# Attention phase: the joint q/k/v ring load is split into a q/k load and a v load, with their own semaphores, lead and reuse waits

A Trainium2 kernel in raw Bass, reviewed for correctness before it was run.

## The reference

~~~python
import numpy as np
import jax
import jax.numpy as jnp
def _softmax(x, axis=-1):
    return jax.nn.softmax(x, axis=axis)
def _gelu(x):
    return jax.nn.gelu(x, approximate=True)
def _silu(x):
    return jax.nn.silu(x)
def _sigmoid(x):
    return jax.nn.sigmoid(x)
def _layernorm(x, axis=-1, eps=1e-05):
    m = jnp.mean(x, axis=axis, keepdims=True)
    v = jnp.var(x, axis=axis, keepdims=True)
    return (x - m) / jnp.sqrt(v + eps)
def _scatter_add(tgt, idx, src, axis=0):
    return tgt.at[idx].add(src)
def _segment_sum(src, seg, n):
    return jax.ops.segment_sum(src, seg, n)
kernel_name = 'mk_macaron_d1_jaxref_r4_484ca6'
def setup_inputs(seed: int=0):
    np.random.seed(seed)
    _w = jnp.asarray
    def _L0_attn_setup():
        import jax, jax.numpy as jnp
        import numpy as np
        B, T, D = (4, 512, 256)
        H = 4
        K = D // H
        V = D // H
        M = 64
        GATE_LOGIT_NORMALIZER = 8.0
        NORM_EPS = 1e-05
        def _swish(x):
            return x * jax.nn.sigmoid(x)
        def _gsa_recurrence(q, k, v, s, g, scale):
            b, t, h, dk = q.shape
            dv = v.shape[-1]
            m = s.shape[-1]
            def step(carry, inp):
                hk, hv = carry
                q_t, k_t, v_t, s_t, g_t = inp
                ge = jnp.exp(g_t)
                hk = hk * ge[:, :, None, :] + k_t[..., :, None] * s_t[..., None, :]
                logits = jnp.einsum('bhk,bhkm->bhm', q_t * scale, hk)
                p = jax.nn.softmax(logits, axis=-1)
                hv = hv * ge[..., :, None] + s_t[..., :, None] * v_t[..., None, :]
                o_t = jnp.einsum('bhm,bhmv->bhv', p, hv)
                return ((hk, hv), o_t)
            init = (jnp.zeros((b, h, dk, m), q.dtype), jnp.zeros((b, h, m, dv), q.dtype))
            xs = tuple((jnp.moveaxis(a, 1, 0) for a in (q, k, v, s, g)))
            _, o = jax.lax.scan(step, init, xs)
            return jnp.moveaxis(o, 0, 1)
        key = jax.random.key(seed)
        ks = jax.random.split(key, 6)
        sc = lambda n: 1.0 / np.sqrt(n)
        return {'x': jax.random.normal(ks[0], (B, T, D), jnp.float32), 'Wq': jax.random.normal(ks[1], (D, H * K), jnp.float32) * sc(D), 'Wk': jax.random.normal(ks[2], (D, H * K), jnp.float32) * sc(D), 'Wv': jax.random.normal(ks[3], (D, H * V), jnp.float32) * sc(D), 'Wf': jax.random.normal(ks[4], (D, H * M), jnp.float32) * sc(D), 'g_norm_w': jnp.ones((V,), jnp.float32), 'Wo': jax.random.normal(ks[5], (H * V, D), jnp.float32) * sc(H * V)}
    _L0_attn_in = _L0_attn_setup()
    def _L0_ffn_setup():
        import jax, jax.numpy as jnp
        import numpy as np
        D_MODEL, D_FF, D2, DL = (256, 1024, 64, 64)
        D1 = D_FF // D2
        BATCH, SEQ = (2, 256)
        KERNEL_SCALE = D2 ** 0.5
        key = jax.random.key(seed)
        ks = jax.random.split(key, 7)
        xav = lambda k, shape, fan: jax.random.normal(k, shape, jnp.float32) * (2.0 / sum(fan)) ** 0.5
        x = jax.random.normal(ks[0], (BATCH, SEQ, D_MODEL), jnp.float32)
        m1 = xav(ks[1], (D_MODEL, DL), (D_MODEL, DL))
        m2 = xav(ks[2], (DL, D1, D2), (DL, D_FF))
        mb = jax.random.normal(ks[3], (D1, D2), jnp.float32)
        w1 = xav(ks[4], (D_MODEL, D1, D2), (D_MODEL, D_FF))
        w2 = xav(ks[5], (D2, D1, D_MODEL), (D_FF, D_MODEL)) * KERNEL_SCALE
        b2 = jax.random.normal(ks[6], (D_MODEL,), jnp.float32)
        return {'x': x, 'm1': m1, 'm2': m2, 'mb': mb, 'w1': w1, 'w2': w2, 'b2': b2}
    _L0_ffn_in = _L0_ffn_setup()
    _d = {'L0_attn_x': _L0_attn_in['x'], 'L0_attn_Wq': _L0_attn_in['Wq'], 'L0_attn_Wk': _L0_attn_in['Wk'], 'L0_attn_Wv': _L0_attn_in['Wv'], 'L0_attn_Wf': _L0_attn_in['Wf'], 'L0_attn_g_norm_w': _L0_attn_in['g_norm_w'], 'L0_attn_Wo': _L0_attn_in['Wo'], 'L0_ffn_m1': _L0_ffn_in['m1'], 'L0_ffn_m2': _L0_ffn_in['m2'], 'L0_ffn_mb': _L0_ffn_in['mb'], 'L0_ffn_w1': _L0_ffn_in['w1'], 'L0_ffn_w2': _L0_ffn_in['w2'], 'L0_ffn_b2': _L0_ffn_in['b2']}
    _x0 = _d['L0_attn_x']
    _d['L0_attn_x'] = jax.random.normal(jax.random.fold_in(jax.random.key(seed), 1), (32, 512, 256), dtype=_x0.dtype)
    del _x0
    return _d
def reference(L0_attn_x, L0_attn_Wq, L0_attn_Wk, L0_attn_Wv, L0_attn_Wf, L0_attn_g_norm_w, L0_attn_Wo, L0_ffn_m1, L0_ffn_m2, L0_ffn_mb, L0_ffn_w1, L0_ffn_w2, L0_ffn_b2):
    def _L0_attn_ref(x, Wq, Wk, Wv, Wf, g_norm_w, Wo):
        import jax, jax.numpy as jnp
        import numpy as np
        B, T, D = (4, 512, 256)
        H = 4
        K = D // H
        V = D // H
        M = 64
        GATE_LOGIT_NORMALIZER = 8.0
        NORM_EPS = 1e-05
        def _swish(x):
            return x * jax.nn.sigmoid(x)
        def _gsa_recurrence(q, k, v, s, g, scale):
            b, t, h, dk = q.shape
            dv = v.shape[-1]
            m = s.shape[-1]
            def step(carry, inp):
                hk, hv = carry
                q_t, k_t, v_t, s_t, g_t = inp
                ge = jnp.exp(g_t)
                hk = hk * ge[:, :, None, :] + k_t[..., :, None] * s_t[..., None, :]
                logits = jnp.einsum('bhk,bhkm->bhm', q_t * scale, hk)
                p = jax.nn.softmax(logits, axis=-1)
                hv = hv * ge[..., :, None] + s_t[..., :, None] * v_t[..., None, :]
                o_t = jnp.einsum('bhm,bhmv->bhv', p, hv)
                return ((hk, hv), o_t)
            init = (jnp.zeros((b, h, dk, m), q.dtype), jnp.zeros((b, h, m, dv), q.dtype))
            xs = tuple((jnp.moveaxis(a, 1, 0) for a in (q, k, v, s, g)))
            _, o = jax.lax.scan(step, init, xs)
            return jnp.moveaxis(o, 0, 1)
        b, t, d = x.shape
        q = _swish((x @ Wq).reshape(b, t, H, K))
        k = _swish((x @ Wk).reshape(b, t, H, K))
        v = (x @ Wv).reshape(b, t, H, V)
        f = jax.nn.log_sigmoid((x @ Wf).reshape(b, t, H, M)) / GATE_LOGIT_NORMALIZER
        s = 1.0 - jnp.exp(f)
        o = _gsa_recurrence(q, k, v, s, f, scale=K ** (-0.5))
        o = o * jax.lax.rsqrt(jnp.mean(o * o, axis=-1, keepdims=True) + NORM_EPS) * g_norm_w
        return o.reshape(b, t, H * V) @ Wo
    def _L0_ffn_ref(x, m1, m2, mb, w1, w2, b2):
        import jax, jax.numpy as jnp
        import numpy as np
        D_MODEL, D_FF, D2, DL = (256, 1024, 64, 64)
        D1 = D_FF // D2
        BATCH, SEQ = (2, 256)
        KERNEL_SCALE = D2 ** 0.5
        x_shape = x.shape
        xf = x.reshape(-1, x_shape[-1])
        d1 = w1.shape[1]
        lr = xf @ m1
        mask_logits = jnp.einsum('bl,lxy->bxy', lr, m2) + mb
        quant_mask = jnp.argmax(mask_logits, axis=-1)
        w1p = jnp.transpose(w1, (1, 2, 0))
        w2p = jnp.transpose(w2, (1, 0, 2))
        j = jnp.arange(d1)[None, :]
        w = w1p[j, quant_mask]
        mid = jnp.einsum('ai,aji->aj', xf, w)
        relu = jax.nn.relu(mid)
        v = w2p[j, quant_mask]
        res = jnp.einsum('ai,aij->aj', relu, v) + b2
        return res.reshape(x_shape)
    x = L0_attn_x
    x = x + 0.5 * _L0_ffn_ref(_layernorm(x, axis=-1), L0_ffn_m1, L0_ffn_m2, L0_ffn_mb, L0_ffn_w1, L0_ffn_w2, L0_ffn_b2)
    x = x + _L0_attn_ref(_layernorm(x, axis=-1), L0_attn_Wq, L0_attn_Wk, L0_attn_Wv, L0_attn_Wf, L0_attn_g_norm_w, L0_attn_Wo)
    x = x + 0.5 * _L0_ffn_ref(_layernorm(x, axis=-1), L0_ffn_m1, L0_ffn_m2, L0_ffn_mb, L0_ffn_w1, L0_ffn_w2, L0_ffn_b2)
    return x
_drawn_inputs = setup_inputs
def setup_inputs(seed=0):
    import zlib
    import numpy as np
    out = dict(_drawn_inputs(seed))
    spreads = {'L0_attn_g_norm_w': (1.0, 0.2)}
    factors = {'L0_attn_Wq': 8.0, 'L0_attn_Wk': 8.0}
    for name, (base, spread) in spreads.items():
        noise = np.random.default_rng([zlib.crc32(name.encode()), seed]).standard_normal(out[name].shape)
        drawn = base * np.exp(spread * noise) if base else spread * noise
        out[name] = jnp.asarray(drawn.astype(out[name].dtype))
    for name, factor in factors.items():
        out[name] = (out[name] * factor).astype(out[name].dtype)
    return out
~~~

## The kernel before

This version passed the check below.

Parts that the change does not touch are left out, as marked.

~~~python
from contextlib import ExitStack
import concourse.bass as bass
from concourse import mybir
P = 128
BLOCK = 32
class Tile:
    def __init__(self, n0, base, tiles, i=None, unroll=2):
        self.n = n0 if i is None else i * unroll + n0
        self.row = self.n - base
        self.slot = n0 % 2
        self.half = n0 // 2 if i is None else i * (unroll // 2) + n0 // 2
        self.ring = n0 % 4
        self.chunk = (n0 - base) % 4
        self.quarter = n0 // 4 if i is None else i * (unroll // 4) + n0 // 4
        self.seq = (n0 - base) // 4 if i is None else i * (unroll // 4) + (n0 - base) // 4
        self.last = base + tiles
    def has(self, lag):
        return not isinstance(self.n, int) or 0 <= self.n - lag < self.last
def after(eng, sem, tile, lag=0):
    if tile.has(lag):
        eng.wait_ge(sem, tile.n + (1 - lag))
def after_dma(eng, sems, tile, lag=0):
    if tile.has(lag):
        eng.wait_ge(sems[tile.slot], tile.half * 16 + 16 * (1 - lag // 2))
def after_ring_dma(eng, sems, tile, lag=0):
    if tile.has(lag):
        back, ring = divmod(tile.ring - lag, 4)
        eng.wait_ge(sems[ring], tile.quarter * 16 + 16 * (1 + back))
def after_moves(eng, sems, tile, lag=0):
    if tile.has(lag):
        eng.wait_ge(sems[tile.slot], (tile.half * 16 + 16 * (1 - lag // 2)) * (P // BLOCK))
class Phase:
    def __init__(self, stages, tiles, base, unroll, longest_lag, starts_at, opening=None, closing=None):
        self.stages = [(*entry, 0)[:3] for entry in stages]
# ... lines 35 to 62 left out
def build(nc, a, out, tiles, d_model, d_ff, d2, d_low, heads):
    f32, f16, bf16 = mybir.dt.float32, mybir.dt.float16, mybir.dt.bfloat16
    ALU = mybir.AluOpType
    ACT = mybir.ActivationFunctionType
    AX = mybir.AxisListType
    KD = d_model // P
    KF = d_ff // P
    GROUPS = d_ff // d2
    BANK = 512
    EPS = 1e-5
    S_LOW = 64.0
    S_UP = 64.0
    S_DOWN = 16.0
    FFN_SCALE = 0.5 / (S_UP * S_DOWN)
    FLOOR = -3.0e38
    FAR_BELOW = -(2.0 ** 40)
    S_ATT = 64.0
    HD = d_model // heads
    PAIRS = d_model // P
    CHUNKS = 4
    GATE = 1.0 / 8.0
    QK_SCALE = float(HD) ** -0.5
    MIDDLE = P // 2
    ctx = ExitStack()
    with ctx:
        def sb(name, shape, dt=f32):
            return ctx.enter_context(nc.sbuf_tensor(name, shape, dt))
        def sem(name):
            return ctx.enter_context(nc.semaphore(name))
        def pair(name):
            return [sem(f"{name}0"), sem(f"{name}1")]
        def four(name):
            return [sem(f"{name}{r}") for r in range(4)]
        banks = ctx.enter_context(nc.psum_tensor("banks", [P, 8 * BANK], f32))
# ... lines 97 to 140 left out
        MASKS = 5 + P // HD
        masks_zeroed, masks_made, wo_scaled = sem("masks_zeroed"), sem("masks_made"), sem("wo_scaled")
        class Norm:
# ... lines 144 to 160 left out
            def load(self, sp, t, src_t):
                after(sp, self.centred, t, lag=2)
                sp.dma_start(self.x[:, t.slot], src_t[t.row]).then_inc(self.loaded[t.slot], 16)
            def stats(self, dve, t, made=None):
                after(dve, self.centred, t, lag=2)
# ... lines 166 to 212 left out
        with ExitStack() as staging:
            def st(name, shape, dt=f32):
                return staging.enter_context(nc.sbuf_tensor(name, shape, dt))
# ... lines 216 to 385 left out
        def ffn_phase(src, dst, base, starts_at, low_ps, res_ps, projected=None):
            src_t = src.rearrange("(t p) d -> t p d", p=P)
            dst_t = dst.rearrange("(t p) d -> t p d", p=P)
            UNROLL, LONGEST_LAG = (4 if projected is not None else 8), 4
            D = d_model
            PER_BANK = BANK // P
            logits_ps, mid_ps = bank(1, 2), [bank(3, 2), bank(5, 2)]
            xT_hl = norm.xT_hl
            in_first = projected is not None
            def is_first(t):
                return isinstance(t.n, int) and t.row == 0
            def on_sync(sp):
                def load_residual(t):
                    after(sp, out_made, t, lag=2)
                    sp.dma_start(x_res[:, t.slot], src_t[t.row]).then_inc(res_loaded[t.slot], 16)
                def store(t):
                    after(sp, out_made, t)
                    sp.dma_start(dst_t[t.row], x_out[:, t.slot]).then_inc(out_stored[t.slot], 16)
                def store_projected(t):
                    after(sp, vf_scaled, t)
                    after(sp, swish_made, t)
                    sp.dma_start(projected[t.row], qkvf_out[:, t.slot, 0:3]).then_inc(qkvf_stored[t.slot], 16)
                def store_gates(t):
                    after(sp, S["gate_low"], t)
                    sp.dma_start(gates_by_tile[t.row], gates_out[:, t.ring]).then_inc(gates_stored[t.ring], 16)
                def begin():
                    if not in_first:
# ... lines 413 to 422 left out
                if in_first:
                    stages = [(lambda t: norm.load(sp, t, src_t), 6), (first_only(load_low_rank_in, sp), 6),
                              (first_only(load_up, sp), 5),
                              (load_residual, 0), (store, -2),
                              (lambda t: norm.move_blocks(sp, t), 4), (first_only(load_down, sp), 3),
                              (first_only(load_projection(0, "Wq"), sp), 2), (first_only(load_projection(1, "Wk"), sp), 1),
# ... lines 429 to 432 left out
                else:
                    stages = [(lambda t: norm.load(sp, t, src_t), 6), (load_residual, 0), (store, -2),
                              (lambda t: norm.move_blocks(sp, t), 4)]
                return Phase(stages, tiles, base, UNROLL, LONGEST_LAG, starts_at, begin, finish_stores)
            def on_gpsimd(pool):
                def add_bias(t):
# ... lines 439 to 449 left out
                if in_first:
                    stages += [(lambda t: norm2.low(pool, t), -4), (lambda t: norm2.centre(pool, t), -2), (gate_low, -7),
                               (first_only(make_attention_consts, pool), 0)]
                    return Phase(stages, tiles, base, UNROLL, LONGEST_LAG, starts_at,
                                 lambda: make_ffn_consts(pool))
                return Phase(stages, tiles, base, UNROLL, LONGEST_LAG, starts_at)
            def on_scalar(act):
                def mid_high(t):
# ... lines 458 to 484 left out
                def gate_high(t):
                    after(act, S["gate_logsig"], t)
                    after_ring_dma(act, gates_stored, t, lag=4)
                    nc.scalar.activation(gates_out[:, t.ring, 1], logsig[:, t.slot], ACT.Exp, scale=GATE)
                    nc.scalar.activation(halves_of(gates_out[:, t.ring])[:, 0], logsig[:, t.slot], ACT.Copy
# ... lines 490 to 497 left out
                if in_first:
                    stages = [high, (first_only(round_up, act), 3), (lambda t: norm2.high(act, t, qk_projected), -4),
                              (mid_high, 0), (scale_vf, -5), (low_high, 2), (first_only(round_down, act), 2),
                              (swish, -5), (gate_softplus, -5), (gate_high, -6),
                              (first_only(round_attention, act), -4)]
                    return Phase(stages, tiles, base, UNROLL, LONGEST_LAG, starts_at,
                                 lambda: round_low_rank(act))
                return Phase([(low_high, 2), high, (mid_high, 0)], tiles, base, UNROLL, LONGEST_LAG, starts_at)
            def on_vector(dve):
                groups = runmax[:, :].rearrange("p (g d) -> p g d", g=GROUPS)
# ... lines 508 to 553 left out
                if in_first:
                    stages = [(finish, -2), (gate_logsig, -6), (lambda t: norm.stats(dve, t), 5),
# ... lines 556 to 561 left out
                              (first_only(scale_out_weights, dve), -3), (first_only(rest_of_attention, dve), -4)]
                    return Phase(stages, tiles, base, UNROLL, LONGEST_LAG, starts_at,
                                 lambda: set_ffn_consts(dve))
                stages = [(finish, -2), (lambda t: norm.stats(dve, t), 5), (low_low, 2), (first_max, 1),
                          (reached, 1), (lambda t: norm.aggregate(dve, t), 5),
                          (lambda t: norm.turn_blocks(dve, t), 4), (reject, 1), (mid_low, 0)]
                return Phase(stages, tiles, base, UNROLL, LONGEST_LAG, starts_at)
            def on_tensor(pe):
                def mask_logits(t):
# ... lines 571 to 588 left out
                def up(t):
# ... lines 590 to 592 left out
                    elif is_first(t):
                        pe.wait_ge(S["AB_masked"], tiles + 2)
                    elif isinstance(t.n, int) and t.row == 1 and not in_first:
                        pe.wait_ge(S["logit_made"], tiles)
                        pe.wait_ge(S["decay_col_made"], tiles // CHUNKS * (CHUNKS - 1))
# ... lines 598 to 666 left out
                else:
                    stages = [(mask_logits, 1), (low_rank, 2), (up, 0), (pick, 0), (down, -1)]
                return Phase(stages, tiles, base, UNROLL, LONGEST_LAG, starts_at)
            return on_sync, on_gpsimd, on_scalar, on_vector, on_tensor
        def attention_phase(src, projected, dst, starts_at):
            src_t = src.rearrange("(t p) d -> t p d", p=P)
            dst_t = dst.rearrange("(t p) d -> t p d", p=P)
            base, UNROLL, LONGEST_LAG = 0, 4, 6
            D = d_model
            fb = sb
            bank_G, bank_T, bank_state, bank_pair = bank(0), bank(1), bank(2), bank(3, 2)
            bank_logits, bank_PtT, bank_o = bank(5), bank(6), bank(7)
            L_ps, col_ps = bank_logits[:, 0:D], bank_logits[:, D:D + PAIRS]
            o_ps, out_ps = bank_o[:, 0:D], bank_o[:, D:2 * D]
            PtT_ps = bank_PtT[:, 0:D]
            G_ps, decay_ps = bank_G[:, 0:D], bank_G[:, D:2 * D]
            pair_ps = bank_pair[:, :].rearrange("p (z b c) -> p z b c", z=2, b=2)
            qkv = fb("qkv", [P, 4, 3, D])
            gates = fb("gates", [P, 4, 2, D])
            mixed = fb("mixed", [P, 4, 1, D])
            expG = fb("expG", [P, 4, D])
            expnG = fb("expnG", [P, 2, D])
            decay_rows = fb("decay_rows", [P, 4, D])
            decay_own = fb("decay_own", [P, 4, D])
            decay_col = fb("decay_col", [P, 4, PAIRS])
            St = fb("St", [P, 4, D])
            kT_StT = fb("kT_StT", [P, 4, 2, PAIRS, P])
            PtT = fb("PtT", [P, 2, PAIRS, P])
            masked = fb("masked", [P, 2, 2, 2, PAIRS * P])
            logit = fb("logit", [P, 2, D])
            minus_top = fb("minus_top", [P, 2, heads])
            prob = fb("prob", [P, 2, D])
            total = fb("total", [P, 2, heads])
            inv_total = fb("inv_total", [P, 2, heads])
            Pt = fb("Pt", [P, 2, D])
            state = fb("state", [P, 2, 2, PAIRS, P])
            state_sum = fb("state_sum", [P, 2, PAIRS, P])
            o_raw = fb("o_raw", [P, 2, D])
            o_sq = fb("o_sq", [P, 2, D])
            o_sum = fb("o_sum", [P, 2, heads])
            o_sum_eps = fb("o_sum_eps", [P, 2, heads])
            o_rms = fb("o_rms", [P, 2, heads])
            o_norm = fb("o_norm", [P, 2, D])
            o_blocks = fb("o_blocks", [P, 2, D])
            oT_32 = fb("oT_32", [P, 2, KD, P])
            oT = fb("oT", [P, 2, 2, KD, P], f16)
            o_moved = pair("o_moved")
            gates_loaded, mixed_loaded, qkv_loaded = four("gates_loaded"), four("mixed_loaded"), four("qkv_loaded")
            mixed_rows = gates_d[MIDDLE:tiles * P - MIDDLE].rearrange("(t p) n d -> t p n d", p=P)
            res_loaded, x_res, x_out = pair("att_res_loaded"), att_x_res, att_x_out
            def heads_of(ap):
                return ap.rearrange("p (h m) -> p h m", h=heads)
            def pairs_of(ap):
                return ap.rearrange("p (a c) -> p a c", a=PAIRS)
            def per_head(ap):
                return ap.rearrange("p (h a) -> p h a", a=1).broadcast_to([P, heads, HD])
            LATER = range(1, CHUNKS)
            EARLIER = range(0, CHUNKS - 1)
            def after_chunk(eng, sem, t, counted, lag=0):
                chunk = (t.chunk - lag) % CHUNKS
                if chunk in counted and t.has(lag):
                    seq = t.seq + (t.chunk - lag) // CHUNKS
                    eng.wait_ge(sem, seq * len(counted) + chunk - counted[0] + 1)
            def after_last_chunk(eng, sem, t, counted, lag):
                if (t.chunk - lag) % CHUNKS not in counted:
                    lag += 1
                after_chunk(eng, sem, t, counted, lag)
            def on_sync(sp):
                def load_gates(t):
                    after(sp, S["St_made"], t, lag=4)
                    sp.dma_start(gates[:, t.ring], gates_by_tile[t.row]).then_inc(gates_loaded[t.ring], 16)
                def load_mixed(t):
                    if t.chunk:
                        after_chunk(sp, S["decay_col_done"], t, LATER, lag=4)
                        sp.dma_start(mixed[:, t.ring], mixed_rows[t.row - 1, :, 0:1]
                                     ).then_inc(mixed_loaded[t.ring], 16)
                def load_qkv(t):
                    after(sp, S["o_done"], t, lag=4)
                    sp.dma_start(qkv[:, t.ring], projected[t.row]).then_inc(qkv_loaded[t.ring], 16)
                def load_residual(t):
                    after(sp, S["att_res_added"], t, lag=2)
                    sp.dma_start(x_res[:, t.slot], src_t[t.row]).then_inc(res_loaded[t.slot], 16)
                def store(t):
                    after(sp, S["att_res_added"], t)
                    sp.dma_start(dst_t[t.row], x_out[:, t.slot]).then_inc(att_stored[t.slot], 16)
                def move_o(t):
                    after(sp, S["o_turned"], t)
                    for b in range(P // BLOCK):
                        rows = slice(b * BLOCK, (b + 1) * BLOCK)
                        sp.dma_start(oT_32[:, t.slot, :, rows], o_blocks[rows, t.slot]).then_inc(o_moved[t.slot], 16)
                def begin():
                    for r in range(4):
                        sp.wait_ge(gates_stored[r], 16 * 8)
                    for s in range(2):
                        sp.wait_ge(qkvf_stored[s], 16 * 16)
                        sp.wait_ge(out_stored[s], 16 * 16)
                def finish_stores():
                    for s in range(2):
                        sp.wait_ge(att_stored[s], 16 * tiles // 2)
                return Phase([(load_residual, -4), (load_qkv, 2), (load_gates, 4), (load_mixed, 4), (store, -5),
                              (move_o, -3)],
                             tiles, base, UNROLL, LONGEST_LAG, starts_at, begin, finish_stores)
            def on_gpsimd(pool):
                def is_first(t):
                    return isinstance(t.n, int) and t.n == 0
                def own_decay(t):
                    if t.chunk:
                        after_chunk(pool, S["decay_rows_made"], t, LATER)
                        after_chunk(pool, S["Hk_made"], t, LATER, lag=4)
                        nc.gpsimd.tensor_tensor(
                            pairs_of(decay_own[:, t.ring]), pairs_of(decay_rows[:, t.ring]),
                            own_head[:, :].rearrange("p (a c) -> p a c", a=1).broadcast_to([P, PAIRS, P]),
                            ALU.mult).then_inc(S["decay_own_made"], 1)
                def weight(t):
                    after(pool, S["prob_made"], t)
                    after(pool, S["PtT_done"], t, lag=2)
                    nc.gpsimd.tensor_tensor(Pt[:, t.slot], prob[:, t.slot], expG[:, t.ring],
                                            ALU.mult).then_inc(S["Pt_made"], 1)
                def rms(t):
                    after(pool, S["o_sum_made"], t)
                    nc.gpsimd.tensor_tensor(o_sum_eps[:, t.slot], o_sum[:, t.slot],
                                            eps_sum_col[:, :].broadcast_to([P, heads]),
                                            ALU.add).then_inc(S["o_sum_eps_made"], 1)
                    after(pool, S["o_sum_eps_made"], t)
                    nc.gpsimd.tensor_tensor(o_rms[:, t.slot], o_sum_eps[:, t.slot],
                                            minus_half[:, :].broadcast_to([P, heads]),
                                            ALU.pow).then_inc(S["o_rms_made"], 1)
                    after(pool, S["o_rms_made"], t)
                    after(pool, S["o_turned"], t, lag=2)
                    nc.gpsimd.tensor_tensor(heads_of(o_norm[:, t.slot]), heads_of(o_raw[:, t.slot]),
                                            per_head(o_rms[:, t.slot]), ALU.mult).then_inc(S["o_norm_made"], 1)
                def o_low(t):
                    after(pool, S["o_high_made"], t)
                    nc.gpsimd.tensor_tensor(oT[:, t.slot, 1], oT_32[:, t.slot], oT[:, t.slot, 0], ALU.subtract
                                            ).then_inc(S["o_low_made"], 1)
                return Phase([(rms, -2), (weight, 0), (own_decay, 2), (o_low, -4)],
                             tiles, base, UNROLL, LONGEST_LAG, starts_at)
            def on_scalar(act):
                def exp_sums(t):
                    after(act, S["G_done"], t)
                    after(act, S["St_made"], t, lag=2)
                    nc.scalar.activation(expnG[:, t.slot], G_ps, ACT.Exp, scale=-1.0
                                         ).then_inc(S["expnG_made"], 1)
                    after(act, S["Pt_made"], t, lag=4)
                    nc.scalar.activation(expG[:, t.ring], G_ps, ACT.Exp).then_inc(S["expG_made"], 1)
                    if t.chunk:
                        after_chunk(act, S["decay_own_made"], t, LATER, lag=4)
# ... lines 814 to 835 left out
                def evacuate_PtT(t):
                    after(act, S["PtT_done"], t)
                    after(act, S["o_done"], t, lag=2)
                    nc.scalar.activation(PtT[:, t.slot], pairs_of(PtT_ps), ACT.Copy).then_inc(S["PtT_made"], 1)
                def square_sums(t):
# ... lines 841 to 847 left out
                def o_high(t):
                    after_moves(act, o_moved, t)
                    after(act, S["proj_done"], t, lag=2)
                    nc.scalar.activation(oT[:, t.slot, 0], oT_32[:, t.slot], ACT.Copy
                                         ).then_inc(S["o_high_made"], 1)
                return Phase([(evacuate_PtT, -1), (evacuate_T, 1), (square_sums, -2),
                               (softmax_exp, 0), (o_high, -4), (exp_sums, 2)],
                             tiles, base, UNROLL, LONGEST_LAG, starts_at)
            def on_vector(dve):
                def make_St(t):
                    after(dve, S["expnG_made"], t)
                    after_ring_dma(dve, gates_loaded, t)
                    after(dve, S["o_done"], t, lag=4)
                    nc.vector.scalar_tensor_tensor(St[:, t.ring], gates[:, t.ring, 1], 1.0, expnG[:, t.slot],
                                                   ALU.subtract, ALU.mult, reverse0=True
                                                   ).then_inc(S["St_made"], 1)
                def mask_AB(t):
# ... lines 865 to 871 left out
                    after(dve, S["L_done"], t, lag=2)
                    after(dve, S["o_done"], t, lag=4)
                    nc.vector.tensor_tensor(
                        masked[:, t.slot, :, which].rearrange("p z b (a t) -> p z (b a) t", a=PAIRS),
# ... lines 876 to 908 left out
                        after_chunk(dve, S["state_sum_made"], t, EARLIER, lag=1)
                        after(dve, S["L_done"], t, lag=2)
                        nc.vector.tensor_tensor(state[:, t.slot, 0], state_sum[:, 0],
                                                pairs_of(decay_own[:, t.ring]), ALU.mult
                                                ).then_inc(S["Hk_made"], 1)
                def decay_Hv(t):
                    if isinstance(t.n, int) and t.n == 0:
                        nc.vector.memset(state[:, :, 1], 0.0)
                    if t.chunk:
                        after_chunk(dve, S["decay_col_made"], t, LATER)
                        after_chunk(dve, S["state_sum_made"], t, EARLIER, lag=1)
                        after(dve, S["o_done"], t, lag=2)
                        for z in range(2):
                            own = slice(z * HD, (z + 1) * HD)
                            last = nc.vector.tensor_tensor(
                                state[own, t.slot, 1, :, own], state_sum[own, 1, :, own],
                                decay_col[own, t.ring].rearrange("p (a c) -> p a c", c=1).broadcast_to([HD, PAIRS, HD]),
                                ALU.mult)
                        last.then_inc(S["Hv_made"], 1)
                def divide_o(t):
                    after(dve, S["o_done"], t)
                    after(dve, S["inv_total_made"], t)
                    after(dve, S["o_norm_made"], t, lag=2)
                    nc.vector.tensor_tensor(heads_of(o_raw[:, t.slot]), heads_of(o_ps),
                                            per_head(inv_total[:, t.slot]), ALU.mult
                                            ).then_inc(S["o_raw_made"], 1)
                def turn_o(t):
                    after(dve, S["o_norm_made"], t)
                    after(dve, S["o_low_made"], t, lag=2)
                    nc.vector.transpose(o_blocks[:, t.slot], o_norm[:, t.slot]).then_inc(S["o_turned"], 1)
                def finish(t):
                    after(dve, S["proj_done"], t)
                    after_dma(dve, res_loaded, t)
                    after_dma(dve, att_stored, t, lag=2)
                    nc.vector.scalar_tensor_tensor(x_out[:, t.slot], out_ps, HD ** 0.5 / S_ATT,
                                                   x_res[:, t.slot], ALU.mult, ALU.add
                                                   ).then_inc(S["att_res_added"], 1)
                return Phase([(divide_o, -2), (decay_Hv, 0), (scale_logits, 0),
                               (mask_AB, 1, 2), (finish, -5), (add_states, 0), (decay_Hk, 1), (turn_o, -3),
                               (invert_totals, 0), (make_St, 2)],
                             tiles, base, UNROLL, LONGEST_LAG, starts_at)
            def on_tensor(pe):
                def is_first(t):
                    return isinstance(t.n, int) and t.n == 0
                def transpose_kSt(t):
                    if is_first(t):
                        pe.wait_ge(runmax_made, tiles)
                    after_ring_dma(pe, qkv_loaded, t)
                    after(pe, S["St_made"], t)
                    after(pe, S["T_made"], t, lag=1)
                    for n, rows in enumerate((qkv[:, t.ring, 1], St[:, t.ring])):
                        for a in range(PAIRS):
                            at = (n * PAIRS + a) * P
                            last = nc.tensor.transpose(bank_T[:, at:at + P], rows[:, a * P:(a + 1) * P],
                                                       ident32[:, :])
                    last.then_inc(S["T_done"], 1)
                def head_products(which, left, right, done):
                    for z in range(2):
                        rows = slice(z * HD, (z + 1) * HD)
                        for a in range(PAIRS):
                            last = nc.tensor.matmul(pair_ps[:, z, which, a * P:(a + 1) * P],
                                                    left(rows, a), right(rows, a), start=True, stop=True)
                    last.then_inc(done, 1)
                def products_A(t):
                    if is_first(t):
                        pe.wait_ge(mid_low_made, tiles)
                    after(pe, S["T_made"], t)
                    after(pe, S["AB_masked"], t, lag=1)
                    qT = pairs_of(qkv[:, t.ring, 0])
                    head_products(0, lambda r, a: kT_StT[r, t.ring, 0, a], lambda r, a: qT[r, a], S["A_done"])
                def products_B(t):
                    after(pe, S["PtT_made"], t)
                    pe.wait_ge(S["AB_masked"], t.n + 2)
                    head_products(1, lambda r, a: kT_StT[r, t.ring, 1, a], lambda r, a: PtT[r, t.slot, a],
                                  S["B_done"])
                def with_state(t, dst, left, which, made, inner, right, done):
                    after_chunk(pe, made, t, LATER)
                    for a in range(PAIRS):
                        if t.chunk:
                            nc.tensor.matmul(dst[:, a * P:(a + 1) * P], left[:, a],
                                             state[:, t.slot, which, a], start=True, stop=True)
                        for z in range(2):
                            at = a * P + z * HD
                            last = nc.tensor.matmul(dst[:, at:at + HD], inner[:, z, a * P:(a + 1) * P],
                                                    right[:, at:at + HD], start=(t.chunk == 0),
                                                    stop=True,
                                                    skip_group_check=True)
                    last.then_inc(done, 1)
                def logits(t):
                    after(pe, S["AB_masked"], t)
                    after_last_chunk(pe, S["decay_col_made"], t, LATER, lag=-1)
                    after(pe, S["logit_made"], t, lag=1)
                    with_state(t, L_ps, pairs_of(qkv[:, t.ring, 0]), 0, S["Hk_made"], masked[:, t.slot, :, 0],
                               St[:, t.ring], S["L_done"])
                def read_out(t):
                    if is_first(t):
                        pe.wait_ge(swish_made, tiles)
                    pe.wait_ge(S["AB_masked"], t.n + 3)
                    after(pe, S["o_raw_made"], t, lag=1)
                    after(pe, S["att_res_added"], t, lag=4)
                    with_state(t, o_ps, PtT[:, t.slot], 1, S["Hv_made"], masked[:, t.slot, :, 1],
                               qkv[:, t.ring, 2], S["o_done"])
                def update_states(t):
                    if t.chunk < CHUNKS - 1:
                        after_last_chunk(pe, S["state_sum_made"], t, EARLIER, lag=1)
                        k, v = qkv[:, t.ring, 1], qkv[:, t.ring, 2]
                        for n, (left, right) in enumerate(((k, St[:, t.ring]), (St[:, t.ring], v))):
                            for a in range(PAIRS):
                                cols = slice(a * P, (a + 1) * P)
                                at = (n * PAIRS + a) * P
                                last = nc.tensor.matmul(bank_state[:, at:at + P], left[:, cols], right[:, cols],
                                                        start=True, stop=True)
                        last.then_inc(S["update_done"], 1)
                def log_gate_sums(t):
                    if is_first(t):
                        pe.wait_ge(masks_made, MASKS)
                        pe.wait_ge(out_made, tiles)
                    after_ring_dma(pe, gates_loaded, t)
                    after(pe, S["expG_made"], t, lag=1)
                    after_last_chunk(pe, S["decay_rows_made"], t, LATER, lag=1)
                    now = halves_of(gates[:, t.ring])
                    for part in range(2):
                        last = nc.tensor.matmul(G_ps, ramp16[:, :], now[:, part],
                                                start=(part == 0), stop=(part == 1))
                    if t.chunk:
                        after_ring_dma(pe, mixed_loaded, t)
                        between = halves_of(mixed[:, t.ring])
                        for part in range(2):
                            last = nc.tensor.matmul(decay_ps, ones16[:, :], between[:, part],
                                                    start=(part == 0), stop=(part == 1))
                    last.then_inc(S["G_done"], 1)
                    if t.chunk:
                        after(pe, S["logit_made"], t, lag=2)
                        after_last_chunk(pe, S["decay_col_made"], t, LATER, lag=1)
                        for a in range(PAIRS):
                            for part in range(2):
                                last = nc.tensor.matmul(col_ps[:, a:a + 1],
                                                        between[:, part, a * P:(a + 1) * P], ones16[:, 0:1],
                                                        start=(part == 0), stop=(part == 1))
                        last.then_inc(S["decay_col_done"], 1)
                def project_out(t):
                    if is_first(t):
                        pe.wait_ge(highs_made, 7)
                        pe.wait_ge(lows_made, 6)
                    after(pe, S["o_low_made"], t)
                    after(pe, S["o_raw_made"], t, lag=-3)
                    after(pe, S["att_res_added"], t, lag=1)
                    three(out_ps, lambda p, k: oT[:, t.slot, p, k], lambda p, k: wo_hl[:, p, k],
                          KD).then_inc(S["proj_done"], 1)
                def transpose_Pt(t):
                    after(pe, S["Pt_made"], t)
# ... lines 1060 to 1063 left out
                    last.then_inc(S["PtT_done"], 1)
                return Phase([(transpose_kSt, 1), (logits, 0), (products_A, 1),
                              (products_B, -1), (project_out, -5), (update_states, 0), (log_gate_sums, 2),
                              (read_out, -1), (transpose_Pt, 0)],
# ... lines 1068 to 1072 left out
        qkvf_stored, qkvf_ps = pair("qkvf_stored"), bank(7)
        gates_stored = four("gates_stored")
        def halves_of(gates):
            return gates[:, 0].bitcast(f16).rearrange("p (n d) -> p n d", n=2)
        S = {n: sem(n) for n in (
# ... lines 1078 to 1082 left out
            "update_done", "state_sum_made", "Hk_made", "Hv_made",
            "o_done", "o_raw_made", "o_sum_made", "o_sum_eps_made", "o_rms_made",
            "o_norm_made", "o_turned", "o_high_made", "o_low_made",
            "proj_done", "att_res_added")}
# ... lines 1087 to 1092 left out
        x1 = nc.dram_tensor("x1", [tiles * P, d_model], f32, kind="Internal").ap()
        x2 = nc.dram_tensor("x2", [tiles * P, d_model], f32, kind="Internal").ap()
        projected = nc.dram_tensor("projected", [tiles, P, 3, d_model], f32, kind="Internal").ap()
        gates_d = nc.dram_tensor("gates_d", [tiles * P, 2, d_model], f32, kind="Internal").ap()
        gates_by_tile = gates_d.rearrange("(t p) n d -> t p n d", p=P)
        ATTENTION_AT = tiles + 3
        SECOND_AT = ATTENTION_AT + tiles + 3
        sync_1, gpsimd_1, scalar_1, vector_1, tensor_1 = ffn_phase(
            a["x"], x1, 0, 0, bank(0)[:, d_model:d_model + P], bank(0)[:, 0:d_model], projected)
        sync_2, gpsimd_2, scalar_2, vector_2, tensor_2 = attention_phase(x1, projected, x2, ATTENTION_AT)
        sync_3, gpsimd_3, scalar_3, vector_3, tensor_3 = ffn_phase(
            x2, out, tiles, SECOND_AT, bank(0)[:, 0:P], bank(7)[:, 0:d_model])
# ... lines 1105 to 1120 left out
INPUTS = {
# ... lines 1122 to 1125 left out
def kernel(**inputs):
# ... lines 1127 to 1132 left out
    for short, name in INPUTS.items():
# ... lines 1134 to 1138 left out
        a[short] = nc.dram_tensor(f"in_{name}", arr.shape, _mybir.dt.from_np(arr.dtype), kind="ExternalInput").ap()
# ... lines 1140 to 1142 left out
    out = nc.dram_tensor("out", (tokens, d_model), _mybir.dt.float32, kind="ExternalOutput").ap()
# ... lines 1144 to 1147 left out
~~~

## The change

The single `load_qkv` DMA becomes `load_qk` and `load_v`, each with four ring semaphores. On the tensor engine, q and k of a tile are last read by `logits` and `update_states`, which run in the same trip as `read_out` of the previous tile and ahead of it. Their ring slot is therefore free one tile earlier than the v slot, so `load_qk` can run at lead 3 behind `o_done` with lag 5 while `load_v` keeps lead 2 and lag 4. The transposes then wait only for q and k, and `update_states` waits for v.

~~~diff
--- before.py
+++ after.py
@@ -710,9 +710,10 @@
             o_blocks = fb("o_blocks", [P, 2, D])
             oT_32 = fb("oT_32", [P, 2, KD, P])
             oT = fb("oT", [P, 2, 2, KD, P], f16)
             o_moved = pair("o_moved")
-            gates_loaded, mixed_loaded, qkv_loaded = four("gates_loaded"), four("mixed_loaded"), four("qkv_loaded")
+            gates_loaded, mixed_loaded = four("gates_loaded"), four("mixed_loaded")
+            qk_loaded, v_loaded = four("qk_loaded"), four("v_loaded")
             mixed_rows = gates_d[MIDDLE:tiles * P - MIDDLE].rearrange("(t p) n d -> t p n d", p=P)
             res_loaded, x_res, x_out = pair("att_res_loaded"), att_x_res, att_x_out
             def heads_of(ap):
                 return ap.rearrange("p (h m) -> p h m", h=heads)
@@ -739,11 +740,14 @@
                     if t.chunk:
                         after_chunk(sp, S["decay_col_done"], t, LATER, lag=4)
                         sp.dma_start(mixed[:, t.ring], mixed_rows[t.row - 1, :, 0:1]
                                      ).then_inc(mixed_loaded[t.ring], 16)
-                def load_qkv(t):
+                def load_qk(t):
+                    after(sp, S["o_done"], t, lag=5)
+                    sp.dma_start(qkv[:, t.ring, 0:2], projected[t.row, :, 0:2]).then_inc(qk_loaded[t.ring], 16)
+                def load_v(t):
                     after(sp, S["o_done"], t, lag=4)
-                    sp.dma_start(qkv[:, t.ring], projected[t.row]).then_inc(qkv_loaded[t.ring], 16)
+                    sp.dma_start(qkv[:, t.ring, 2], projected[t.row, :, 2]).then_inc(v_loaded[t.ring], 16)
                 def load_residual(t):
                     after(sp, S["att_res_added"], t, lag=2)
                     sp.dma_start(x_res[:, t.slot], src_t[t.row]).then_inc(res_loaded[t.slot], 16)
                 def store(t):
@@ -762,9 +766,9 @@
                         sp.wait_ge(out_stored[s], 16 * 16)
                 def finish_stores():
                     for s in range(2):
                         sp.wait_ge(att_stored[s], 16 * tiles // 2)
-                return Phase([(load_residual, -4), (load_qkv, 2), (load_gates, 4), (load_mixed, 4), (store, -5),
+                return Phase([(load_residual, -4), (load_qk, 3), (load_v, 2), (load_gates, 4), (load_mixed, 4), (store, -5),
                               (move_o, -3)],
                              tiles, base, UNROLL, LONGEST_LAG, starts_at, begin, finish_stores)
             def on_gpsimd(pool):
                 def is_first(t):
@@ -952,9 +956,9 @@
                     return isinstance(t.n, int) and t.n == 0
                 def transpose_kSt(t):
                     if is_first(t):
                         pe.wait_ge(runmax_made, tiles)
-                    after_ring_dma(pe, qkv_loaded, t)
+                    after_ring_dma(pe, qk_loaded, t)
                     after(pe, S["St_made"], t)
                     after(pe, S["T_made"], t, lag=1)
                     for n, rows in enumerate((qkv[:, t.ring, 1], St[:, t.ring])):
                         for a in range(PAIRS):
@@ -1008,8 +1012,9 @@
                     after(pe, S["att_res_added"], t, lag=4)
                     with_state(t, o_ps, PtT[:, t.slot], 1, S["Hv_made"], masked[:, t.slot, :, 1],
                                qkv[:, t.ring, 2], S["o_done"])
                 def update_states(t):
+                    after_ring_dma(pe, v_loaded, t)
                     if t.chunk < CHUNKS - 1:
                         after_last_chunk(pe, S["state_sum_made"], t, EARLIER, lag=1)
                         k, v = qkv[:, t.ring, 1], qkv[:, t.ring, 2]
                         for n, (left, right) in enumerate(((k, St[:, t.ring]), (St[:, t.ring], v))):
~~~

## The check

The check is the build for the chip, then a run in the instruction-level simulator with its race detector on. The run must end, and the outputs must be finite and agree with the reference within bounds. The ways it can end:

A. it passes
B. a data race: two accesses to the same memory (SBUF, PSUM or DRAM) that nothing orders, a PSUM bank conflict among them
C. a semaphore race: a wait that different increments can meet, or an increment or clear that is not ordered with a wait and can change what the wait sees
D. deadlock or hang: instructions wait on each other for ever, whether the build finds the cycle, the simulator stops, or the run times out
E. NaN or inf turns up in an output or on the way
F. wrong values: finite, but they differ from the reference by more than the check allows
G. a read of memory that was never written or still holds another tile's data, or an access out of bounds
H. the build refuses the kernel: no space, an operand or instruction that the hardware rules do not allow, or a check of the builder such as low-precision accumulation
I. the chip stops the program with an error

## The review, before the run

**Order on the tensor engine.** In trip n the listed stages run `transpose_kSt(n+1)`, `logits(n)`, `products_A(n+1)`, `products_B(n-1)`, `project_out(n-5)`, `update_states(n)`, `log_gate_sums(n+2)`, `read_out(n-1)`, `transpose_Pt(n)`. The Trainium skill's TensorE page says matmuls complete in program order. So `o_done` of tile t-5, posted in trip t-4, covers `logits(t-4)` and `update_states(t-4)`. These are the last visible readers of q and k in the slot that tile t takes. In steady state lag 5 is sound: for t = 5 the wait is `o_done >= 1`, posted in trip 1 after `update_states(1)`.

**First reuse of the ring.** This is the place that deserves the least trust. The ring has four slots, so tile 4 is the first to write over a used one, slot 0.
- `after(sp, S["o_done"], t, lag=5)` first asks `tile.has(5)`. For static n = 4 that is `0 <= -1`, which is false, so no wait is emitted.
- If tile 4 fell in the rolled loop, the wait would be `o_done >= 4 + (1 - 5) = 0`, which is always true.
- The old lag 4 gave `o_done >= 1` here. The new argument leans on `read_out(-1)`, which does not exist.

**What else could hold `load_qk(4)` back.** It is issued on the sync engine in trip 1. The latest attention wait before it is in trip 0: `load_gates(4)` waits `St_made >= 1`. `load_mixed(4)` is skipped because its chunk is 0, and the stores and moves have negative tiles. `begin()` waits only for stores of the earlier phase.

`St_made(0)` comes from the vector engine after `expnG_made` and `gates_loaded`, neither of which depends on q or k. `transpose_kSt(0)`, the first reader of slot 0, itself waits for `St_made` of tile 0. `products_A(0)`, `logits(0)` and `update_states(0)` come later still. The DMA into `qkv[:, 0, 0:2]` is therefore unordered with a tile-0 read of k.

Nothing on the sync engine waits on `qk_loaded[0]` itself. The skill's DMA page says sharing a queue does not order two DMAs.

**Secondary effects of the same gap.** If `qk_loaded[0]` could receive tile 4's increments without order against the wait for 16 in `transpose_kSt(0)`, that would be a semaphore hazard. The memory accesses precede those completion increments, so the data conflict should be reported first. With no detector, tile 0 could compute with tile 4's k and give finite wrong values.

**Checked and found safe.**
- v slot: `load_v(t)` waits `o_done >= t-3`, which covers `read_out(t-4)`; tile 4 waits `>= 1`.
- v arrival: `after_ring_dma(pe, v_loaded, t)` stands before the chunk test, so it runs on every tile. `update_states(t)` in trip t precedes `read_out(t)` in trip t+1.
- Counts: each ring semaphore gains 16 per four tiles, and the waits ask for `quarter * 16 + 16`.
- q/k arrival: `transpose_kSt(t)` waits `qk_loaded` before `products_A(t)`, `logits(t)` and `update_states(t)`.
- Deadlock: for t ≥ 5, `load_qk(t)` is issued in trip t-3 and needs `read_out(t-5)` from trip t-4, whose loads were issued earlier.
- Shapes: `qkv[:, ring, 0:2]` matches `projected[row, :, 0:2]`, and index 2 matches on both sides.
- DRAM: `begin()` still precedes every attention load, and the earlier lead stays behind `load_gates` at lead 4.
- Resources: there are four more semaphores and no more SBUF or PSUM. The total count is not visible, but the increase is small.

Chances: A 3%, B 83%, C 7%, D 1%, E 1%, F 3%, G 1%, H 1%, I 0%.

Forecast: B.

## The result

The version failed with a data race.

~~~text
RaceCondition: Single-core race (core 0)
READ(qkv) without proper synchronization with prior op WRITE(qkv) that updates qk_loaded0 to 32, but this READ only waited on qk_loaded0 >= 16. The prior op is SDMA packets on HWDGE queue of SP (qSPDynamicHW) engines 0,1,2,3,4,5,6,7,8,9,10,11,12,13,14,15 (#1698 on engine 0).
Prior Instruction I-707 :  SP DMACopy out=[dt.float32@qkv_set:[[3072, 128], [1, 512]]] in=[dt.float32@projected_set+393216:[[768, 128], [1, 512]]] queue=qSPDynamicHW mode=Copy oob_is_err=True cce_op=AluOpType.bypass single_packet=False ant_dge_precooked=True  update:S[qk_loaded0]+=16
Current Instruction I-9780 :  PE Matmult wait:S[v_loaded0]>=16 out=[dt.float32@banks_set+1024:[[4096, 128], [1, 128]]] in=[dt.float32@St_set:[[1024, 128], [1, 128]], dt.float32@qkv_set+256:[[3072, 128], [1, 128]]] start_tensor_calc=True stop_tensor_calc=True tile_size=(128, 128) tile_position=(0, 0) 
~~~

## The repair

A later version passed the same check. Against the failing version:

~~~diff
--- before.py
+++ after.py
@@ -736,19 +736,19 @@
                 def load_gates(t):
                     after(sp, S["St_made"], t, lag=4)
                     sp.dma_start(gates[:, t.ring], gates_by_tile[t.row]).then_inc(gates_loaded[t.ring], 16)
                 def load_mixed(t):
                     if t.chunk:
                         after_chunk(sp, S["decay_col_done"], t, LATER, lag=4)
                         sp.dma_start(mixed[:, t.ring], mixed_rows[t.row - 1, :, 0:1]
                                      ).then_inc(mixed_loaded[t.ring], 16)
                 def load_qk(t):
-                    after(sp, S["o_done"], t, lag=5)
+                    after(sp, S["G_done"], t, lag=2)
                     sp.dma_start(qkv[:, t.ring, 0:2], projected[t.row, :, 0:2]).then_inc(qk_loaded[t.ring], 16)
                 def load_v(t):
                     after(sp, S["o_done"], t, lag=4)
                     sp.dma_start(qkv[:, t.ring, 2], projected[t.row, :, 2]).then_inc(v_loaded[t.ring], 16)
                 def load_residual(t):
                     after(sp, S["att_res_added"], t, lag=2)
                     sp.dma_start(x_res[:, t.slot], src_t[t.row]).then_inc(res_loaded[t.slot], 16)
                 def store(t):
                     after(sp, S["att_res_added"], t)
~~~

## Why

**Which access is which.** The message can be decoded from printed shapes. One tile of `projected` holds `P * 3 * d_model` = 128 * 768 = 98304 elements. The DMA source offset 393216 is 4 * 98304, so I-707 is `load_qk` of tile 4. Its destination starts at offset 0 of each 3072-element row of `qkv` and is 512 elements long, which is ring slot 0, q and k. It takes `qk_loaded0` to 32, the second increment of that ring semaphore.

The reader I-9780 takes `St` and `qkv_set+256`, which is k in slot 0, and writes `banks_set+1024`, the start of `bank(2)`, which is `bank_state`. That is the first product in `update_states`. Its `v_loaded0>=16` is `tile.quarter * 16 + 16` with quarter 0, so the tile is 0. The `qk_loaded0 >= 16` it relied on is the earlier wait in `transpose_kSt` for tile 0.

So `load_qk(4)` refills slot 0, and nothing makes it follow `update_states(0)`.

**The line at fault.** It is `after(sp, S["o_done"], t, lag=5)`. A four-slot ring is first reused by tile 4. The lag-5 wait stands for "`update_states(t-4)` is over" by pointing at `read_out(t-5)`, which runs later in the same trip. For tile 4 that is `read_out(-1)`, which does not exist.
- With static n = 4, `has(5)` tests `0 <= -1` and no wait is emitted.
- With a rolled tile, the value would be 4 + (1 - 5) = 0, which is always met.

From tile 5 the proxy exists: the wait is `o_done >= 1`, posted by `read_out(0)` after `update_states(1)`. Of the tiles that reuse a slot, only tile 4 is unguarded. Before the change, lag 4 gave tile 4 `o_done >= 1`.

No earlier wait on the sync engine closes the gap. Taking stages in listed order, tile 4 has lead 3 and is issued in trip 1. The last attention wait before it is that of `load_gates(4)` in trip 0, for `St_made >= 1`. `make_St(0)` does not depend on any reader of q or k.

**The repair.** The one changed line is `after(sp, S["G_done"], t, lag=2)`, which waits for `G_done >= t - 1`, posted by `log_gate_sums(t-2)`. That stage has lead 2, so tile t-2 runs in trip t-4. It stands behind `logits` and `update_states` of tile t-4 in the tensor engine's stage list. The last visible reads of q and k in the slot are therefore over when the increment is made, since matmuls complete in program order.

For tile 4, `has(2)` is true and the wait is `G_done >= 3`, posted in trip 0 after `update_states(0)`. The proxy exists for every t from 2 on, so the first reuse is covered like the rest.

The same wait orders the new write after the old one. `transpose_kSt(t-4)` waited for the earlier load before `log_gate_sums(t-2)` was issued.

This cures the race rather than hiding it. In each trip `log_gate_sums` also precedes `read_out`, so the new release point comes earlier in program order than the lag-5 one. Tiles 2 and 3 gain waits for `G_done` of 1 and 2 that slot reuse does not need. The split of the load, the `v_loaded` wait and the leads are unchanged in the passing version.

**Not settled.** The body of `Phase` is left out, so trip order is taken from the stage lists. The message names one pair. It does not say why `transpose_kSt(0)` or `products_A(0)`, which also read slot 0, were not the ones reported.

## On a chip

It could do harm: tile 4's k may land in slot 0 while `update_states(0)` still reads tile 0's k, giving finite but wrong states for later tiles with no error. This rests on the code, and on the Trainium skill's architecture overview, which states that engines run in parallel and synchronize only through semaphores. No chip run is shown.

## The review in hindsight

The forecast was right, in letter, line and tile. The deciding step was evaluating the new wait at the first reuse instead of stopping at the sound steady state: "For static n = 4 that is `0 <= -1`, which is false, so no wait is emitted." It then closed the escape by searching for another wait on the sync engine and finding only `St_made >= 1`, which no reader of q or k precedes.

There is a real flaw. The review lists `logits(0)` among the later readers of slot 0. Tile 0 has chunk 0, and in `with_state` the q operand is used only under `if t.chunk:`, so `logits(0)` does not read `qkv` at all. The tile-0 readers of q and k in the printed code are `transpose_kSt`, `products_A` and `update_states`, and the tool named the last of these. The forecast did not depend on this.

## What to carry to other kernels

When a reuse wait is moved to a semaphore of a different tile, evaluate it at the first tile that reuses a slot, not only in steady state. If the lag exceeds the ring depth, the first reuse points at a tile before the start, and a helper that drops or zeroes such waits leaves that transfer unguarded unless another wait covers it. Prefer a stage on the last reader's own engine that follows it in the same trip and whose tile already exists at the first reuse. Check that this engine completes those instructions in program order, and that readers on other engines are covered too. Then count the semaphore value for that tile by hand.
